# A change to a kernel

A Trainium2 kernel in raw Bass. Each change is traced through the code before it is run; then its result is given, and at the end why.

## The inputs

From the reference program:

~~~python
kernel_name = 'mk_perceiver_d2_seqx_r4_b8f390'
~~~

The reference program's inputs, by name, type and shape:

~~~text
x: float32 [16, 64, 256]
ctx_1024: float32 [16, 1601, 256]
mask_BxS_ik1: int32 [16, 64]
L0_xattn_Wq: float32 [256, 256]
L0_xattn_bq: float32 [256]
L0_xattn_Wk: float32 [256, 256]
L0_xattn_bk: float32 [256]
L0_xattn_Wv: float32 [256, 256]
L0_xattn_bv: float32 [256]
L0_xattn_Wfc: float32 [256, 256]
L0_xattn_bfc: float32 [256]
L0_attn_W_DQ: float32 [128, 16]
L0_attn_W_UQ: float32 [16, 128]
L0_attn_W_DKV: float32 [256, 16]
L0_attn_W_UKV: float32 [32, 256]
L0_attn_W_QR: float32 [64, 16]
L0_attn_W_KR: float32 [64, 16]
L0_attn_W_O: float32 [16, 16]
L0_attn_q_norm_w: float32 [16]
L0_attn_k_norm_w: float32 [16]
L0_ffn_tile_sigs: float32 [8, 32]
L0_ffn_W: float32 [8, 256, 256]
L0_ffn_b: float32 [8, 256]
L1_xattn_Wq: float32 [256, 256]
L1_xattn_bq: float32 [256]
L1_xattn_Wk: float32 [256, 256]
L1_xattn_bk: float32 [256]
L1_xattn_Wv: float32 [256, 256]
L1_xattn_bv: float32 [256]
L1_attn_W_in: float32 [2056, 256]
L1_attn_conv_w: float32 [512, 1, 4]
L1_attn_conv_b: float32 [512]
L1_attn_A_log: float32 [8, 64]
L1_attn_D: float32 [8]
L1_attn_dt_bias: float32 [8]
L1_attn_W_out: float32 [256, 512]
L1_ffn_gate_w: float32 [64, 256]
L1_ffn_gate_bias: float32 [64]
L1_ffn_We_gate: float32 [64, 256, 128]
L1_ffn_We_up: float32 [64, 256, 128]
L1_ffn_We_down: float32 [64, 128, 256]
L1_ffn_Ws_gate: float32 [256, 128]
L1_ffn_Ws_up: float32 [256, 128]
L1_ffn_Ws_down: float32 [128, 256]
~~~

## The kernel

This version passes the check below. Parts that the changes do not touch are left out, as marked.

~~~python
import math
from contextlib import ExitStack
import numpy as np
import concourse.bass as bass
from concourse import mybir
F32 = mybir.dt.float32
I32 = mybir.dt.int32
BF16 = mybir.dt.bfloat16
ALU = mybir.AluOpType
ACT = mybir.ActivationFunctionType
AX = mybir.AxisListType.X
ds = bass.ds
P = 128
B, S, D = 16, 64, 256
T = B * S
NT = T // P
DH = D // P
NK = 1601
KC = NK // P
# ... lines 20 to 24 left out
NH, DS = 8, 64
CI = NH * DS // P
LV = 6
# ... lines 28 to 32 left out
def bc(ap, axis, n):
    shape = list(ap.shape)
    shape.insert(axis, n)
    return ap.unsqueeze(axis).broadcast_to(shape)
def wait(eng, sem, value):
    if isinstance(value, int) and value <= 0:
        return
    eng.wait_ge(sem, value)
def perceiver(nc, a, out):
    with ExitStack() as ctx:
        def sb(name, shape, dt=F32, own=ctx, side="left"):
            return own.enter_context(nc.sbuf_tensor(name, shape, dt, side=side))
        def sem(name):
            return ctx.enter_context(nc.semaphore(name))
        ps = ctx.enter_context(nc.psum_tensor("ps", [P, 8, 512], F32))
# ... lines 48 to 93 left out
        def ln_scalar(act, r):
            for j in range(NT):
                act.wait_ge(s_tr, r * NT + j + 1)
                nc.scalar.copy(xnT[:, :, j * P:(j + 1) * P],
# ... lines 98 to 124 left out
        class Weights:
            def __init__(self, own, s, side="left"):
                self.own, self.s, self.loads, self.side = own, s, [], side
            def put(self, name, shape, src, dt=F32):
                t = sb("w_" + name, shape, dt, own=self.own, side=self.side)
                self.loads.append((t[:], src, self.s))
                return t
            def plain(self, name, src, dt=F32):
                return self.put(name, list(a[src].shape), a[src], dt)
            def rows(self, name, src):
                n = a[src].shape[0] // P
                return self.put(name, [P, n, a[src].shape[1]], a[src].rearrange("(h p) e -> p h e", h=n))
            def on_all(self, name, src):
                return self.put(name, [P, a[src].shape[0]], a[src].partition_broadcast(P))
        def issue(eng, loads):
            for dst, src, s in loads:
                eng.dma_start(dst, src).then_inc(s, 16)
# ... lines 142 to 197 left out
        def context_buffers(l, own):
            return (sb(l + "ctxN", [P, 2, 2, NC_, D], own=own, side="right"),
                    sb(l + "ctxT", [P, 2, 2, DH, NK], own=own, side="right"))
# ... lines 201 to 206 left out
        def cross_attention(l, weights, masked, bufs, sync_first, sync_second):
# ... lines 208 to 211 left out
            p0 = r * NT
# ... lines 213 to 217 left out
            own = lambda name, shape, dt=F32: sb(l + name, shape, dt, own=st)
# ... lines 219 to 236 left out
            def pe_constants(pe, n, bank):
                for j in range(4):
                    for h in range(DH):
                        mm = pe.matmul(ps[:, bank, j:j + 1], QT[:, h, (4 * n + j) * P:(4 * n + j + 1) * P], bk[:, h:h + 1],
# ... lines 241 to 247 left out
            def vec_carried(dve, n, banks):
                for e in range(DH):
                    dve.wait_ge(s_q2mm, 4 * r + 2 * n + e + 1)
                    dst = Q2T[:, e, n * 512:(n + 1) * 512]
                    if masked:
                        ins = nc.vector.tensor_tensor(dst, ps[:, banks[e], :], w["maskf"][:, n * 512:(n + 1) * 512], ALU.mult)
                    else:
                        ins = nc.vector.tensor_copy(dst, ps[:, banks[e], :])
                    ins.then_inc(s_q2, 1)
            def vec_constants(dve, n, bank):
                dve.wait_ge(s_qb, 2 * r + n + 1)
                tiles = slice(4 * n, 4 * n + 4)
                if masked:
                    nc.vector.scalar_tensor_tensor(rowc[:, tiles], ps[:, bank, 0:4], 1.0 / 16, w["maskcf"][:, tiles],
# ... lines 262 to 265 left out
                else:
                    nc.vector.tensor_scalar(rowc[:, tiles], ps[:, bank, 0:4], 1.0 / 16, None, ALU.mult).then_inc(s_rc, 1)
# ... lines 268 to 272 left out
            UT = own("UT", [P, 2, DH, P])
# ... lines 274 to 280 left out
            with nc.Block(no_gpsimd_drain=True) as block:
                def pe_scores(pe, p, u, q):
                    wait(pe, s_qc, (p + p0) + 1)
                    pe.wait_ge(s_ctxT[u], q * 16 + rt + 16)
                    wait(pe, s_ex, (p + p0))
# ... lines 286 to 292 left out
                def pe_transposes(pe, p, u):
                    pe.wait_ge(s_ex, (p + p0) + 1)
                    for g, (c0, c1) in enumerate(groups):
                        if g < 2:
                            wait(pe, s_pca if g == 0 else s_pcv, 2 * (p + p0))
                        else:
                            pe.wait_ge(s_pca if g == 2 else s_pcv, 2 * (p + p0) + 1)
                        for c in range(c0, c1):
                            k = P if c < KC else KR
                            src = prob[:, u, c:KC * P:KC] if c < KC else prob[:, u, KC * P:NK]
                            mm = pe.transpose(ps[0:k, 4 + g % 2, (c - c0) * P:(c - c0 + 1) * P], src, ident[:])
                        mm.then_inc(s_pt, 1)
                def pe_pv(pe, p, u, q):
                    pe.wait_ge(s_pca, 2 * (p + p0) + 2)
                    pe.wait_ge(s_pcv, 2 * (p + p0) + 2)
                    pe.wait_ge(s_ctx[u], q * 32 + rr + 32)
                    wait(pe, s_un, (p + p0))
                    if not (isinstance(p, int) and p < 2):
                        pe.wait_ge(s_res, p + p0 - 1)
# ... lines 312 to 317 left out
                def pe_ut(pe, p, u):
                    pe.wait_ge(s_un, (p + p0) + 1)
                    wait(pe, s_uc, (p + p0))
# ... lines 321 to 335 left out
                def pe_out(pe, p, u):
                    if masked:
                        pe.wait_ge(s_v, p + 1)
                    else:
                        pe.wait_ge(s_uc, p + p0 + 1)
                    src, ww = (vT, w["wfc"]) if masked else (UT, wv)
                    for h in range(DH):
                        mm = pe.matmul(ps[:, 6, D:2 * D], src[:, u, h, :], ww[:, h, :], start=h == 0, stop=h == DH - 1)
                    mm.then_inc(s_omm, 1)
                @block.tensor
                def _(pe):
# ... lines 347 to 383 left out
                    pe.wait_ge(s_res, p0 + NT - 1)
                    pe_out(pe, NT - 1, 1)
                def vec_max(dve, p, u):
                    dve.wait_ge(s_sc, (p + p0) + 1)
# ... lines 388 to 392 left out
                def copy_group(eng, op, p, u, g, s):
                    c0, c1 = groups[g]
                    eng.wait_ge(s_pt, 4 * (p + p0) + g + 1)
                    if not (isinstance(p, int) and p < 2):
                        wait(eng, s_pv, (p + p0) - 1)
# ... lines 398 to 400 left out
                def vec_norm(dve, p, u):
                    dve.wait_ge(s_pv, (p + p0) + 1)
                    if not (isinstance(p, int) and p < 2):
                        wait(dve, s_ut, (p + p0) - 1)
# ... lines 405 to 407 left out
                def vec_residual(dve, p):
                    dve.wait_ge(s_omm, p + p0 + 1)
# ... lines 410 to 447 left out
                def act_exp(act, p, u):
                    act.wait_ge(s_mx, (p + p0) + 1)
                    if not (isinstance(p, int) and p < 2):
                        wait(act, s_pt, 4 * (p + p0) - 4)
                        wait(act, s_un, (p + p0) - 1)
                    nc.scalar.activation(prob[:, u, :], ps[:, 0:4, :].rearrange("p a n -> p (a n)")[:, 0:NK], ACT.Exp,
                                         bias=nb[:, u:u + 1], scale=1.0 / 16, accum_out=ssum[:, u:u + 1]).then_inc(s_ex, 1)
                def act_ut(act, p, u):
                    act.wait_ge(s_ut, p + p0 + 1)
                    nc.scalar.copy(UT[:, u, :, :], ps[:, 7, 0:D].rearrange("p (h t) -> p h t", h=DH)).then_inc(s_uc, 1)
                def act_v(act, p, u):
                    if masked:
# ... lines 460 to 462 left out
                        for e in range(DH):
                            ins = nc.scalar.activation(vT[:, u, e, :], ps[:, 7, D + e * P:D + (e + 1) * P], ACT.Identity,
                                                       bias=bv[:, e:e + 1])
                        ins.then_inc(s_v, 1)
                @block.scalar
                def _(act):
# ... lines 469 to 473 left out
                    copy_group(act, nc.scalar.copy, 0, 0, 0, s_pca)
                    copy_group(act, nc.scalar.copy, 0, 0, 2, s_pca)
                    def step(p, u):
# ... lines 477 to 479 left out
                        copy_group(act, nc.scalar.copy, p, u, 0, s_pca)
                        copy_group(act, nc.scalar.copy, p, u, 2, s_pca)
# ... lines 482 to 492 left out
                def _(pool):
                    def load_q(p, u):
                        if not (isinstance(p, int) and p < 2):
                            wait(pool, s_sc, (p + p0) - 1)
# ... lines 497 to 510 left out
                def _(sp):
                    def step(p, u, last=False):
                        if not last:
                            sp.wait_ge(s_sc, (p + p0) + 1)
                            load_columns(sp, p + 2, u, ctxT, s_ctxT)
                        if not (isinstance(p, int) and p < 1):
                            sp.wait_ge(s_pv, (p + p0))
# ... lines 518 to 540 left out
        def latent_and_ffn(w, x1):
# ... lines 542 to 562 left out
            def norm_and_composites():
                with ExitStack() as st:
                    own = lambda name, shape, dt=F32: sb("la_" + name, shape, dt, own=st)
# ... lines 566 to 579 left out
                    def tensor(pe):
                        pe.wait_ge(s_lw, n_lw)
                        def tiled(x):
                            return bc(x, 1, 8)
# ... lines 584 to 599 left out
                    def vector_first(dve):
                        dve.wait_ge(s_lw, n_lw)
                        dve.wait_ge(s_vc, 1)
                        nc.vector.tensor_copy(wvc[:], bc(ps[0:HD0, 7, 0:HD0], 1, 8)).then_inc(s_vcc, 1)
# ... lines 604 to 607 left out
                        nc.vector.tensor_copy(hsum[:], bc(c_head[:], 1, 4))
# ... lines 609 to 612 left out
                        for i, x in enumerate((w["qn"], w["kn"])):
                            nc.vector.tensor_tensor(wpick[:, i, :, :], ident[:].rearrange("p (x d) -> p x d", d=16), bc(x[:], 1, 8), ALU.mult)
                        dve.drain()
                        nc.vector.tensor_copy(hpad[:, :, 0:8], bc(c_head[:], 1, 4)).then_inc(s_hp, 1)
# ... lines 617 to 620 left out
                        nc.vector.tensor_tensor(bd[:], ps[:, 4, 0:3 * P].rearrange("p (i e) -> p i e", i=3), bc(c_bd[:], 1, 3), ALU.mult)
                        nc.vector.tensor_tensor(bdv[:], ps[:, 6, 0:P], c_bd[:], ALU.mult)
                        nc.vector.tensor_copy(hsel[:], ps[:, 6, P:2 * P])
                    def vector_last(dve):
# ... lines 625 to 628 left out
                        nc.vector.tensor_tensor(order[:], sc, bc(top[:], 1, NTILE), ALU.is_equal)
                        dve.drain()
                        nc.vector.tensor_tensor(order[:], order[:], bc(rank[:], 2, S), ALU.mult)
# ... lines 632 to 634 left out
                        nc.vector.tensor_tensor(sel[:], order[:], bc(top[:], 1, NTILE), ALU.is_equal)
                        dve.drain()
                        nc.vector.tensor_copy(sel2[:], bc(sel[0:1, :, :], 2, 2))
                    layer_norm(tensor=tensor, vector=vector_first, vector_end=vector_last)
            def latent_attention():
                st = ExitStack()
                own = lambda name, shape, dt=F32: sb("la_" + name, shape, dt, own=st)
                HT = T // 2
# ... lines 643 to 651 left out
                s_ev = sem("la_projection_copied")
# ... lines 653 to 664 left out
                with nc.Block(no_gpsimd_drain=True) as block:
# ... lines 666 to 669 left out
                    def _(pe):
                        def project(n, x):
                            bank = (first_banks, second_banks)[n][x]
# ... lines 673 to 675 left out
                            pe.matmul(ps[:, bank, :], bd[:, i, :], xnT[:, h, n * HT:(n + 1) * HT], start=True, stop=True).then_inc(s_pj, 1)
                        def sums(n):
                            pe.wait_ge(s_sq, 4 * n + 4)
                            bank = 4 if n == 0 else 7
                            if n == 1:
                                pe.wait_ge(s_ev, 7)
                            for x in range(4):
                                mm = pe.matmul(ps[32 * x:32 * x + 32, bank, :], hsum[:].rearrange("p a x -> p (a x)"), sq[:, x, :], start=True, stop=True)
                            mm.then_inc(s_ss, 1)
                        def spread_roots(n):
                            pe.wait_ge(s_rs, n + 1)
                            if n == 0:
                                pe.wait_ge(s_ev, 4)
# ... lines 689 to 693 left out
                        def rotary(n):
                            if n == 0:
                                pe.wait_ge(s_ev, 6)
# ... lines 697 to 701 left out
                        def values(j):
                            if j < 2:
                                pe.wait_ge(s_ev, 8)
                                pe.wait_ge(s_rt, 2)
                            wait(pe, s_vz, 2 * (j - 1))
                            for b in range(2):
                                for h in range(DH):
                                    for par in range(2):
                                        mm = pe.matmul(ps[64 * par:64 * par + 64, 4 + 3 * (j % 2), (b * DH + h) * 64:(b * DH + h + 1) * 64],
                                                       xnT[:, h, (2 * j + b) * S:(2 * j + b + 1) * S],
                                                       bdv[:].rearrange("p (x r d) -> p x r d", r=2, d=16)[:, :, par, :], start=True, stop=True)
# ... lines 713 to 729 left out
                    def _(act):
                        def take(n, x):
                            bank = (first_banks, second_banks)[n][x]
# ... lines 733 to 735 left out
                            nc.scalar.activation(sq[:, x, :], ps[:, bank, :], ACT.Square).then_inc(s_sq, 1)
                            if n == 1:
                                act.wait_ge(s_nm0, x + 1)
                            nc.scalar.activation(raw[:, x, :], ps[:, bank, :], ACT.Copy, scale=nwcol[:, x % 2:x % 2 + 1]).then_inc(s_ev, 1)
                        def root(n):
                            act.wait_ge(s_ss, n + 1)
                            nc.scalar.activation(rms[:, n, :], ps[:, 4 if n == 0 else 7, :], ACT.Sqrt, bias=epscol[:, 0:1], scale=1.0 / HD0).then_inc(s_rt, 1)
                        def spread(n, h):
                            act.wait_ge(s_kn, 2 * n + h + 1)
                            for e in range(4):
                                ins = nc.scalar.activation(kz[:, h, e, n * HT:(n + 1) * HT], kn[:, h, :], ACT.Copy, scale=hmask[:, e:e + 1])
                            ins.then_inc(s_kz, 1)
# ... lines 748 to 757 left out
                    def _(dve):
# ... lines 759 to 761 left out
                        def scale(n):
                            dve.wait_ge(s_rb, n + 1)
                            dve.wait_ge(s_ev, 4 * n + 4)
# ... lines 765 to 773 left out
                        def value_blocks(j):
# ... lines 775 to 777 left out
                            for par in range(2):
                                r = slice(64 * par, 64 * par + 64)
                                nc.vector.tensor_copy(vz[r, 2 * j:2 * j + 2, :, 17 * par:17 * par + 16].rearrange("p b h d -> p (b h) d"),
# ... lines 781 to 783 left out
                        scale(0)
# ... lines 785 to 787 left out
                        scale(1)
# ... lines 789 to 811 left out
                with nc.Block(no_gpsimd_drain=True) as block:
# ... lines 813 to 820 left out
                    def _(pe):
                        def scores(j):
                            u = j % 2
                            wait(pe, s_sb, j - 1)
                            for h in range(DH):
                                for b in range(2):
                                    tk = slice((2 * j + b) * S, (2 * j + b + 1) * S)
                                    for r in range(2):
                                        rows = slice(64 * r, 64 * r + 64)
                                        dst = ps[64 * b:64 * b + 64, 2 * u + r, h * 4 * S:(h + 1) * 4 * S]
                                        pe.matmul(dst, identb[rows, rows], bc(causalb[rows, :], 1, 4), start=True, stop=False)
                                        mm = pe.matmul(dst, qn[rows, h, tk], kz[rows, h, :, tk], start=False, stop=True)
# ... lines 833 to 860 left out
                    def _(dve):
                        def soft(j):
# ... lines 863 to 868 left out
                            nc.vector.tensor_tensor(sm[:, u, :, :, :, :].rearrange("p r h e k -> p (r h e) k"), sc, bc(mx[:, u, :], 2, S),
                                                    ALU.subtract).then_inc(s_sb, 1)
                        def norm(j):
# ... lines 872 to 877 left out
                            nc.vector.tensor_tensor(av[:, u, :, :], o[:, :, 0:HD0], bc(rden[:, u, :], 2, HD0), ALU.mult).then_inc(s_nm, 1)
# ... lines 879 to 884 left out
                    def _(act):
                        for j in range(NT):
                            u = j % 2
                            act.wait_ge(s_sb, j + 1)
                            nc.scalar.activation(sm[:, u, :, :, :, :].rearrange("p r h e k -> p (r h e k)"),
                                                 sm[:, u, :, :, :, :].rearrange("p r h e k -> p (r h e k)"), ACT.Exp,
                                                 scale=float(HD0) ** -0.5).then_inc(s_ex, 1)
                            wait(act, s_av, j - 1)
                            for g in range(2):
                                act.wait_ge(s_pt, 2 * j + g + 1)
                                nc.scalar.copy(pT[:, u, 4 * g:4 * g + 4, :],
                                               ps[:, 4 + g, :].rearrange("p (i t) -> p i t", i=4)).then_inc(s_pc, 1)
                st.close()
            def routed_ffn(first):
# ... lines 899 to 903 left out
                with nc.Block(no_gpsimd_drain=True) as block:
# ... lines 905 to 907 left out
                    def mask(eng, e, h, t):
                        wait(eng, s_mm, t - 1)
                        e.tensor_tensor(xm[:, t % 2, h, :].rearrange("p (b s) -> p b s", s=S), xnT[:, h, :].rearrange("p (b s) -> p b s", s=S),
                                        bc(sel[:, t, :], 1, B), ALU.mult).then_inc(s_m[h], 1)
                    @block.gpsimd
                    def _(pool):
                        for t in range(NTILE):
                            mask(pool, nc.gpsimd, 1, t)
# ... lines 916 to 930 left out
                    def _(dve):
                        for t in range(NTILE):
                            mask(dve, nc.vector, 0, t)
# ... lines 934 to 953 left out
        def weights_mixer(st):
            W = Weights(st, sem("mixer_weights_loaded"))
            w = dict(win=W.rows("win", "L1_attn_W_inT"), wdt=W.rows("wdt", "L1_attn_W_dtT"), wout=W.rows("wout", "L1_attn_W_outT"),
                     cw=W.plain("cw", "L1_attn_conv"), cb=W.plain("cb", "L1_attn_conv_b"), al=W.plain("al", "L1_attn_A_log"),
                     dcol=W.put("dcol", [P, CI], a["L1_attn_D2"][0].partition_broadcast(P)),
                     dcol2=W.put("dcol2", [P, CI], a["L1_attn_D2"][1].partition_broadcast(P)),
# ... lines 960 to 962 left out
        def state_space(w, sync_first):
            st = ExitStack()
            own = lambda name, shape, dt=F32: sb("ss_" + name, shape, dt, own=st)
            win, wdt, wout, cw, cb, al, dcol, dcol2, dtb, c_sel, c_lvl = (
                w[k] for k in ("win", "wdt", "wout", "cw", "cb", "al", "dcol", "dcol2", "dtb", "c_sel", "c_lvl"))
            s_w, n_w = w["loaded"], w["loads"]
            layer_norm()
            xi = own("xi", [P, CI, B, S + 3])
            xc = own("xc", [P, CI, T])
            sz = own("sz", [P, CI, T])
            bT = own("bT", [P, CI, T])
            cT = own("cT", [P, CI, T])
            dt = own("dt", [P, (NT + 3) * NH])
            tmp = own("tmp", [P, 8, NT * NH])
            aneg = own("aneg", [P, CI])
# ... lines 978 to 984 stand in the diff
            segs = xn_flat[:, 0:2 * SEG].rearrange("p (g x) -> p g x", g=2)
            stage = [x.rearrange("p (j l t) -> p j l t", j=2, l=LV) for x in
                     (win[:].rearrange("p h e -> p (h e)")[:, 0:2 * SEG], win[:].rearrange("p h e -> p (h e)")[:, 2 * SEG:4 * SEG],
                      xn_flat[:, 0:2 * SEG], xnT[:].rearrange("p h t -> p (h t)")[:, 0:2 * SEG])]
            seg_rows = nc.dram_tensor("seg_rows", (NH, NT, SEG), F32).ap()
            s_pm = sem("ss_projected")
            s_ev = sem("ss_projection_copied")
            s_dtp = sem("ss_dt_product")
            s_dv = sem("ss_dt_vector_step")
            s_da = sem("ss_dt_scalar_step")
            s_a = sem("ss_A_exp")
# ... lines 996 to 1003 left out
            s_ld = [[sem(f"ss_segments_loaded{c}_{h}") for h in range(2)] for c in range(2)]
            s_lq = [sem(f"ss_segments_staged{q}") for q in range(4)]
            s_e = sem("ss_decay_ready")
            s_fl = sem("ss_left_factors")
            s_fr = sem("ss_right_factors")
            s_gz = sem("ss_G_cleared")
            s_g = sem("ss_pair_products")
            s_gi = sem("ss_G_begun")
            s_gr = sem("ss_G_ready")
            s_y = sem("ss_y_product")
            s_yd = sem("ss_y_plus_Dx")
            s_yz = sem("ss_y_gated")
# ... lines 1016 to 1025 stand in the diff
                    sync_first(sp)
                    for g in range(2):
                        sp.wait_ge(s_sc, g + 1)
                        for jj in range(4):
                            sp.dma_start(seg_rows[:, 4 * g + jj, :], segs[32 * jj:32 * jj + NH, g, :]).then_inc(s_st[g], 16)
                    for c in range(2):
                        for h in range(2):
                            if c == 0:
                                sp.wait_ge(s_st[h], 64)
                            for par in range(2):
                                sp.dma_start(dec[64 * par:64 * par + 64, c, 4 * h:4 * h + 4, :, :].rearrange("p j l t -> p (j l t)"),
                                             seg_rows[2 * c + par, 4 * h:4 * h + 4, :].rearrange("j x -> (j x)").partition_broadcast(64)
                                             ).then_inc(s_ld[c][h], 16)
                    sp.wait_ge(s_pm, 4 * CI)
                    for c in range(2, CI):
                        for q in range(4):
                            if c == 3:
                                sp.wait_ge(s_e, exps[1] + q + 1)
                            for par in range(2):
                                sp.dma_start(stage[q][64 * par:64 * par + 64].rearrange("p j l t -> p (j l t)"),
                                             seg_rows[2 * c + par, 2 * q:2 * q + 2, :].rearrange("j x -> (j x)").partition_broadcast(64)
                                             ).then_inc(s_lq[q], 16)
                @block.tensor
                def _(pe):
# ... lines 1050 to 1055 left out
                    def project(i):
                        wait(pe, s_ev, evicted[i])
# ... lines 1058 to 1067 left out
                    def segments(g):
                        pe.wait_ge(s_ev, g + 1)
# ... lines 1070 to 1074 left out
                                               c_sel[:, a_ * 3 * P:(a_ + 1) * 3 * P], start=True, stop=True)
                        mm.then_inc(s_sg, 1)
                    def turn(j):
                        if j == 0:
                            pe.wait_ge(s_ev, 10)
                            pe.wait_ge(s_cs, CI)
                        wait(pe, s_xd, j - 3)
                        for c in range(CI):
                            mm = pe.transpose(ps[:, 4 + j % 4, c * P:(c + 1) * P], xc[:, c, j * P:(j + 1) * P], ident[:])
                        mm.then_inc(s_xt, 1)
                    def pairs(k):
                        c, j = k // NT, k % NT
# ... lines 1087 to 1133 stand in the diff
                    segments(0)
                    segments(1)
                    for i in range(4, 12):
                        project(i)
                    for i in range(12, 16):
                        project(i)
# ... lines 1140 to 1150 stand in the diff
                    nc.scalar.activation(aneg[:], al[:], ACT.Exp).then_inc(s_a, 1)
                    act.wait_ge(s_dv, 1)
                    nc.scalar.activation(tmp[:, 2, :], tmp[:, 1, :], ACT.Exp, scale=-1.0).then_inc(s_da, 1)
                    act.wait_ge(s_dv, 2)
                    nc.scalar.activation(tmp[:, 4, :], tmp[:, 3, :], ACT.Ln).then_inc(s_da, 1)
                    def evict(i):
                        act.wait_ge(s_pm, i + 1)
                        src = ps[:, 2 * slot[i]:2 * slot[i] + 2, :].rearrange("p a n -> p (a n)")
                        m = columns[i]
                        c = m % CI
                        if m < CI:
                            nc.scalar.copy(xi[:, c, :, 3:S + 3], src.rearrange("p (b s) -> p b s", s=S)).then_inc(s_ev, 1)
                        elif m < 2 * CI:
                            nc.scalar.activation(sz[:, c, :], src, ACT.Silu).then_inc(s_ev, 1)
                        else:
                            nc.scalar.copy((bT if m < 3 * CI else cT)[:, c, :], src).then_inc(s_ev, 1)
                    def decay_half(c, h):
                        act.wait_ge(s_ld[c][h], 32)
# ... lines 1169 to 1183 stand in the diff
                    decay_half(0, 1)
                    evict(9)
                    evict(10)
                    for c in range(CI):
                        act.wait_ge(s_cv, c + 1)
# ... lines 1189 to 1201 stand in the diff
                        w = 32 >> l
                        f = dec[:, c % 2, 4 * h:4 * h + 4, l, :].rearrange("p j (k r w) -> p j k r w", r=2, w=w)[:, :, :, side, :]
                        g = src[:, c, 4 * h * P:(4 * h + 4) * P].rearrange("p (j k r w) -> p j k r w", j=4, r=2, w=w)[:, :, :, side, :]
                        e.tensor_tensor(f, f, g, ALU.mult).then_inc(s, 1)
                @block.gpsimd
                def _(pool):
                    for c in range(CI):
                        for h in range(2):
                            if c == 0:
                                pool.wait_ge(s_ev, 9)
                            factors(pool, nc.gpsimd, c, h, 1, cT, s_fr)
                        if c >= 2:
                            pool.wait_ge(s_yd, 2 * (c - 1))
                            nc.gpsimd.tensor_tensor(yT[:, c - 2, :], yT[:, c - 2, :], sz[:, c - 2, :], ALU.mult).then_inc(s_yz, 1)
                    for c in range(CI - 2, CI):
                        pool.wait_ge(s_yd, 2 * (c + 1))
                        nc.gpsimd.tensor_tensor(yT[:, c, :], yT[:, c, :], sz[:, c, :], ALU.mult).then_inc(s_yz, 1)
                    pool.wait_ge(s_yz, CI)
                @block.vector
                def _(dve):
# ... lines 1222 to 1226 left out
                    nc.vector.tensor_scalar(aneg[:], aneg[:], -1.0, None, ALU.mult)
                    dve.wait_ge(s_dtp, 1)
                    v, av, e, u, lnu, d, z, q = (tmp[:, i, :] for i in range(8))
                    nc.vector.tensor_tensor(v.rearrange("p (j n) -> p j n", n=NH), ps[:, 6, 0:NT * NH].rearrange("p (j n) -> p j n", n=NH),
                                            bc(dtb[:], 1, NT), ALU.add)
# ... lines 1232 to 1252 left out
                    dve.drain()
                    nc.vector.tensor_tensor(dt[:, 0:NT * NH], q, v, ALU.add).then_inc(s_dt, 1)
                    dve.drain()
                    def convolve(c):
                        dve.wait_ge(s_ev, c + 1)
                        acc = xc[:, c, :].rearrange("p (b s) -> p b s", s=S)
                        nc.vector.tensor_scalar(acc, xi[:, c, :, 3:S + 3], cw[:, 4 * c + 3:4 * c + 4], cb[:, c:c + 1], ALU.mult, ALU.add)
                        for k in range(3):
                            dve.drain()
                            last = nc.vector.scalar_tensor_tensor(acc, xi[:, c, :, k:k + S], cw[:, 4 * c + k:4 * c + k + 1], acc,
                                                                  ALU.mult, ALU.add)
                        last.then_inc(s_cv, 1)
# ... lines 1265 to 1286 stand in the diff
                    copy_segments(1)
                    for c in range(1, CI):
                        convolve(c)
                    dve.wait_ge(s_ev, 5)
                    for h in range(2):
                        factors(dve, nc.vector, 0, h, 0, bT, s_fl)
                    for j in range(NT):
                        dve.wait_ge(s_xt, j + 1)
                        nc.vector.tensor_tensor(xdt[:, j, :].rearrange("p (n d) -> p n d", d=DS),
# ... lines 1296 to 1312 stand in the diff
                @block.tensor
                def _(pe):
                    for j in range(NT):
                        for c in range(CI):
                            mm = pe.matmul(ps[:, j, 0:D], yT[:, c, j * P:(j + 1) * P], wout[:, c, :], start=c == 0, stop=c == CI - 1)
                        mm.then_inc(s_o, 1)
                @block.vector
                def _(dve):
                    for j in range(NT):
                        dve.wait_ge(s_o, j + 1)
                        nc.vector.tensor_tensor(xt[:, j, :], xt[:, j, :], ps[:, j, 0:D], ALU.add)
            st.close()
# ... lines 1325 to 1332 left out
        def experts(w):
            st = ExitStack()
            own = lambda name, shape, dt=F32: sb("moe_" + name, shape, dt, own=st)
# ... lines 1336 to 1366 left out
            tiles = own("tiles", [P, E])
# ... lines 1368 to 1392 left out
            with nc.Block(no_gpsimd_drain=True) as block:
# ... lines 1394 to 1432 left out
                def _(act):
                    act.wait_ge(s_gp, 1)
                    nc.scalar.activation(sg[:].rearrange("p j e -> p (j e)"), ps[:, 0, :], ACT.Exp, scale=-1.0).then_inc(s_ge, 1)
                    for j in range(NT + 2):
                        if j < NT:
                            act.wait_ge(s_gu2, j + 1)
                            wait(act, s_hh2, j - 1)
                            nc.scalar.copy(up[:, j % 2, :], ps[:, 4 + j % 2, FE:2 * FE])
                            nc.scalar.activation(hs[:, j % 2, :], ps[:, 4 + j % 2, 0:FE], ACT.Silu).then_inc(s_si2, 1)
                        if 1 <= j < NT + 1:
                            act.wait_ge(s_ht2, j)
                            wait(act, s_dn2, j - 2)
                            nc.scalar.copy(hT[:, (j - 1) % 2, :], ps[:, 6, 0:P]).then_inc(s_hc2, 1)
                        if j >= 2:
                            act.wait_ge(s_dn2, j - 1)
                            wait(act, s_ya2, j - 3)
                            nc.scalar.copy(ysh[:, j % 2, :], ps[:, 7, 0:D]).then_inc(s_yc2, 1)
# ... lines 1450 to 1461 left out
                def _(dve):
# ... lines 1463 to 1476 left out
                    nc.vector.tensor_tensor(sc[:], sg[:], bc(gb[:], 1, NT), ALU.add)
# ... lines 1478 to 1481 left out
                    for a_, w in ((0, 2), (4, 1)):
                        l, r_, o = slice(a_, a_ + w), slice(a_ + w, a_ + 2 * w), slice(a_ + 2 * w, a_ + 3 * w)
# ... lines 1484 to 1492 left out
                    nc.vector.tensor_tensor(cmp[:], bc(gs[:], 2, G), bc(gs[:], 3, G), ALU.is_gt)
                    nc.vector.tensor_tensor(eq[:], bc(gs[:], 2, G), bc(gs[:], 3, G), ALU.is_equal)
                    dve.drain()
                    nc.vector.tensor_tensor(eq[:].rearrange("p j g h -> p j (g h)"), eq[:].rearrange("p j g h -> p j (g h)"),
                                            bc(c_lt[:], 1, NT), ALU.mult)
# ... lines 1498 to 1506 left out
                    nc.vector.tensor_tensor(sc8, sc8, bc(gmask[:], 2, 8), ALU.mult)
                    dve.drain()
                    nc.vector.tensor_tensor(sc8, sc8, bc(goff[:], 2, 8), ALU.add)
# ... lines 1510 to 1529 left out
                    nc.vector.tensor_tensor(cwt[:], cwt[:], bc(tot[:], 2, E), ALU.mult)
                    dve.wait_ge(s_ct, 1)
                    cnt = cmp[:].rearrange("p j g h -> p (j g) h")
                    nc.vector.tensor_tensor(cnt, bc(ps[:, 2, 0:E], 2, 8), bc(c_first[:, 0:8], 1, E), ALU.is_gt)
# ... lines 1534 to 1548 left out
                    nc.vector.tensor_tensor(slot1[:], ps[:, 1, :].rearrange("p (j e) -> p j e", e=E), bc(first[:], 1, NT), ALU.add)
# ... lines 1550 to 1610 left out
            with nc.Block(no_gpsimd_drain=True) as block:
# ... lines 1612 to 1639 left out
                def _(dve):
                    def weight_of(k):
                        nc.vector.tensor_tensor(pick[:], slot1[:], bc(slots8[:, :, k], 2, E), ALU.is_equal)
# ... lines 1643 to 1672 left out
                def _(act):
                    def step(n, m, g, live):
# ... lines 1675 to 1679 left out
                        if live(1):
# ... lines 1681 to 1684 left out
                            nc.scalar.copy(ysb[:, a4, :], ps[:, 4 + a2, 0:D]).then_inc(s_yc, 1)
# ... lines 1686 to 1723 left out
            with nc.Block(no_gpsimd_drain=True) as block:
# ... lines 1725 to 1743 left out
                def _(act):
                    for j in range(1, NT, 2):
                        for k in range(8):
                            ins = nc.scalar.activation(diag[:, j // 2, k, :], ident[:], ACT.Copy, scale=w8[:, j, k:k + 1])
                        ins.then_inc(s_dg, 1)
# ... lines 1749 to 1753 left out
                def _(dve):
                    for j in range(NT):
                        if j % 2 == 0:
                            dve.wait_ge(s_yg[j % RING], 16 * (j // RING + 1))
                            y = yg[:, j % RING, :].rearrange("p (k d) -> p k d", k=8)
                            for k in range(8):
                                ins = nc.vector.scalar_tensor_tensor(xt[:, j, :], y[:, k, :], w8[:, j, k:k + 1], xt[:, j, :], ALU.mult, ALU.add)
                                dve.drain()
                        else:
                            dve.wait_ge(s_ws, j // 2 + 1)
                            ins = nc.vector.tensor_tensor(xt[:, j, :], xt[:, j, :], ps[:, j // 2, 0:D], ALU.add)
                        ins.then_inc(s_ya, 1)
# ... lines 1766 to 1802 left out
def _constants():
# ... lines 1804 to 1810 left out
    ang = pos * np.exp(np.arange(0, 32, 2, dtype=f) * f(-math.log(10000.0) / 32))
    table = np.zeros((S, 32), f)
    table[:, 0::2], table[:, 1::2] = np.sin(ang), np.cos(ang)
    same = r[:, None] // S == r[None, :] // S
    tr, tc = (r % S)[:, None], (r % S)[None, :]
    seg, lvl = [], []
    for l in range(LV):
# ... lines 1818 to 1829 left out
    c["c_col"] = r.astype(f)[:, None].copy()
    c["c_before"] = (r[:, None] < r[None, :]).astype(f)
    tile, row = np.broadcast_to(np.arange(NT), (P, NT)), np.broadcast_to(r[:, None], (P, NT))
# ... lines 1833 to 1837 left out
def _arrays(inputs):
# ... lines 1839 to 1842 left out
    def T_(name, new):
        lay[new] = np.ascontiguousarray(np.swapaxes(t[name], -1, -2))
# ... lines 1845 to 1861 left out
    heads = w_in[:, 2 * NH * DS:].reshape(D, NH, 2 * DS + 1)
    lay["L1_attn_W_inT"] = np.ascontiguousarray(np.concatenate(
        [w_in[:, :2 * NH * DS], heads[:, :, :DS].reshape(D, -1), heads[:, :, DS:2 * DS].reshape(D, -1)], 1))
    lay["L1_attn_W_dtT"] = np.ascontiguousarray(heads[:, :, 2 * DS])
    lay["L1_attn_conv"] = np.ascontiguousarray(t["L1_attn_conv_w"].reshape(CI, P, 4).transpose(1, 0, 2)).reshape(P, CI * 4)
    lay["L1_attn_conv_b"] = column(t["L1_attn_conv_b"])
    lay["L1_attn_A_log"] = column(t["L1_attn_A_log"].reshape(-1))
    lay["L1_attn_D2"] = np.ascontiguousarray(t["L1_attn_D"].reshape(CI, 2).T)
# ... lines 1870 to 1881 left out
def kernel(**inputs):
# ... lines 1883 to 1886 left out
    args = {k: nc.dram_tensor(k, v.shape, mybir.dt.from_np(v.dtype), kind="ExternalInput").ap() for k, v in arrays.items()}
# ... lines 1888 to 1891 left out
~~~

## The check

Each version is built for the chip and then run in the instruction-level simulator with its race detector on. The run must end, and the outputs must be finite and agree with the reference within bounds. A version can fail by a data race, a semaphore race, a deadlock, NaN or inf, wrong values, a read of memory that it has not written, or a refusal by the build. The simulator fills memory that was never written with NaN and refuses most reads of bytes that still belong to an earlier tile.

## Change 1, to the kernel above

~~~diff
--- before.py
+++ after.py
@@ -978,7 +978,14 @@
             xdt = own("xdt", [P, NT, NH * DS])
             SEG = LV * P
             dec = own("dec", [P, 2, NT, LV, P])
-            gm = own("gm", [P, 3, 2, S])
+            gm = own("gm", [P, 2, 4, S])
+            PC = 4 * S
+            DIAG, WHOLE = 2 * S, 3 * S
+            flat = ps[:].rearrange("p k n -> p (k n)")
+            def two_pairs(g):
+                return flat[:, g % 3 * 4 * PC:(g % 3 + 1) * 4 * PC].rearrange("p (x n) -> p x n", x=4)
+            def later_half(x, l):
+                return x.rearrange("... (q side n) -> ... q side n", side=2, n=32 >> l)[..., 1, :]
             chosen = c_lvl[:].bitcast(I32)
             yT = xi[:].rearrange("p c b s -> p (c b s)")[:, 0:CI * T].rearrange("p (c t) -> p c t", c=CI)
             xn_flat = xn[:].rearrange("p j d -> p (j d)")
@@ -1016,10 +1023,10 @@
             columns = [0, 1, 2, 3, 8, 9, 10, 11, 12, 13, 14, 15, 4, 5, 6, 7]
             slot = [0, 1, 2, 3, 2, 3, 0, 1, 2, 3, 0, 1, 0, 1, 0, 1]
             evicted = [0, 0, 0, 0, 3, 4, 0, 0, 5, 6, 7, 8, 11, 12, 13, 14]
-            exps = [2, 4, 8, 12]
-            pair_banks = (4, 6, 0)
+            exps = [2, 6, 10, 14]
+            GROUPS = CI * NT // 2
             def exps_for(c, h):
-                return (exps[c - 1] if c else 0) + (h + 1) * (1 if c < 2 else 2)
+                return (exps[c - 1] if c else 0) + (h + 1) * (2 if c else 1)
             with nc.Block(no_gpsimd_drain=True) as block:
                 @block.sync
                 def _(sp):
@@ -1087,47 +1094,47 @@
                         if j % 4 == 0:
                             pe.wait_ge(s_fl, LV * (2 * c + j // 4 + 1))
                             pe.wait_ge(s_fr, LV * (2 * c + j // 4 + 1))
-                        if k == 0:
-                            pe.wait_ge(s_gz, 2)
-                        wait(pe, s_gr, k - 2)
-                        bank = pair_banks[k % 3]
-                        w = 32
-                        for b in range(2):
-                            t0 = b * S
-                            for par in range(2):
-                                r = slice(64 * par, 64 * par + 64)
-                                f, g = dec[r, c % 2, j, 0, :], dec[r, c % 2, j, 0, :]
-                                pe.matmul(ps[64 * b:64 * b + 32, bank + par, 5 * S + 32:6 * S], f[:, t0:t0 + 32], g[:, t0 + 32:t0 + 64],
-                                          start=True, stop=True)
-                        for q in range(2):
-                            for b in range(2):
-                                t0 = b * S + 32 * q
-                                for par in range(2):
-                                    r = slice(64 * par, 64 * par + 64)
-                                    f = dec[r, c % 2, j, 1, :]
-                                    pe.matmul(ps[64 * b + 32 * q:64 * b + 32 * q + 16, bank + par, 5 * S + 32 * q + 16:5 * S + 32 * q + 32],
-                                              f[:, t0:t0 + 16], f[:, t0 + 16:t0 + 32], start=True, stop=True)
+                        if k in (0, 2, 4):
+                            pe.wait_ge(s_gz, k // 2 + 1)
+                        if k % 2 == 0:
+                            wait(pe, s_gr, k // 2 - 2)
+                        def product(par, p0, p1, at, f, g):
+                            bank, col = k // 2 % 3 * 2 + par, k % 2 * PC + at
+                            dst = ps[p0:p1, bank, col:col + math.prod(g.shape[1:])]
+                            return pe.matmul(dst, f, g, start=True, stop=True)
+                        for l in range(2):
+                            w = 32 >> l
+                            for q in range(1 << l):
+                                for b in range(2):
+                                    t0 = b * S + 2 * w * q
+                                    for par in range(2):
+                                        f = dec[64 * par:64 * par + 64, c % 2, j, l, :]
+                                        product(par, t0, t0 + w, WHOLE + 2 * w * q + w, f[:, t0:t0 + w], f[:, t0 + w:t0 + 2 * w])
                         for l in range(2, LV + 1):
                             for b in range(2):
                                 t0 = b * S
                                 for par in range(2):
                                     r = slice(64 * par, 64 * par + 64)
                                     if l < LV:
-                                        f = g = dec[r, c % 2, j, l, t0:t0 + S]
+                                        f = dec[r, c % 2, j, l, t0:t0 + S]
+                                        mm = product(par, t0, t0 + S, (l - 2) * S // 2, f, later_half(f, l))
                                     else:
                                         f, g = bT[r, c, j * P + t0:j * P + t0 + S], cT[r, c, j * P + t0:j * P + t0 + S]
-                                    mm = pe.matmul(ps[64 * b:64 * b + 64, bank + par, (l - 2) * S:(l - 1) * S], f, g, start=True, stop=True)
-                        mm.then_inc(s_g, 1)
-                    def apply(k):
-                        c, j = k // NT, k % NT
-                        pe.wait_ge(s_gr, k + 1)
+                                        mm = product(par, t0, t0 + S, DIAG, f, g)
+                        if k % 2 == 1:
+                            mm.then_inc(s_g, 1)
+                    def apply(g):
+                        c = 2 * g // NT
+                        pe.wait_ge(s_gr, g + 1)
                         wait(pe, s_yd, 2 * c)
-                        for b in range(2):
-                            for par in range(2):
-                                n = 2 * c + par
-                                r = slice(64 * b, 64 * b + 64)
-                                mm = pe.matmul(ps[64 * par:64 * par + 64, 2 + b, j * S:(j + 1) * S], xdt[r, j, n * DS:(n + 1) * DS],
-                                               gm[r, k % 3, par, :], start=True, stop=True)
+                        for k in (2 * g, 2 * g + 1):
+                            j = k % NT
+                            for b in range(2):
+                                for par in range(2):
+                                    n = 2 * c + par
+                                    r = slice(64 * b, 64 * b + 64)
+                                    mm = pe.matmul(ps[64 * par:64 * par + 64, 6 + b, j * S:(j + 1) * S], xdt[r, j, n * DS:(n + 1) * DS],
+                                                   gm[r, g % 2, par * 2 + k % 2, :], start=True, stop=True)
                         mm.then_inc(s_y, 1)
                     for i in range(4):
                         project(i)
@@ -1140,11 +1147,12 @@
                         turn(2 * (i - 12))
                         turn(2 * (i - 12) + 1)
                     pe.wait_ge(s_ev, 16)
-                    for k in range(CI * NT):
-                        pairs(k)
-                        if k >= 1:
-                            apply(k - 1)
-                    apply(CI * NT - 1)
+                    for g in range(GROUPS):
+                        pairs(2 * g)
+                        pairs(2 * g + 1)
+                        if g >= 1:
+                            apply(g - 1)
+                    apply(GROUPS - 1)
                 @block.scalar
                 def _(act):
                     act.wait_ge(s_w, n_w)
@@ -1169,15 +1177,19 @@
                         x = dec[:, c, 4 * h:4 * h + 4, :, :].rearrange("p j l t -> p (j l t)")
                         nc.scalar.activation(x, x, ACT.Exp, scale=aneg[:, c:c + 1]).then_inc(s_e, 1)
                     def decay_quarter(c, q):
-                        act.wait_ge(s_lq[q], 32 * (c - 1))
-                        act.wait_ge(s_g, (c - 1) * NT)
-                        nc.scalar.activation(dec[:, c % 2, 2 * q:2 * q + 2, :, :].rearrange("p j l t -> p (j l t)"),
-                                             stage[q].rearrange("p j l t -> p (j l t)"), ACT.Exp, scale=aneg[:, c:c + 1]).then_inc(s_e, 1)
-                    def begin(k):
-                        act.wait_ge(s_g, k + 1)
-                        wait(act, s_y, k - 2)
-                        bank = pair_banks[k % 3]
-                        nc.scalar.copy(gm[:, k % 3, :, :], ps[:, bank:bank + 2, 5 * S:6 * S]).then_inc(s_gi, 1)
+                        dst = dec[:, c % 2, 2 * q:2 * q + 2, :, :].rearrange("p j l t -> p (j l t)")
+                        if c == 1:
+                            act.wait_ge(s_ld[1][q // 2], 32)
+                            src = dst
+                        else:
+                            act.wait_ge(s_lq[q], 32 * (c - 1))
+                            act.wait_ge(s_g, (c - 1) * NT // 2)
+                            src = stage[q].rearrange("p j l t -> p (j l t)")
+                        nc.scalar.activation(dst, src, ACT.Exp, scale=aneg[:, c:c + 1]).then_inc(s_e, 1)
+                    def begin(g):
+                        act.wait_ge(s_g, g + 1)
+                        wait(act, s_y, g - 1)
+                        nc.scalar.copy(gm[:, g % 2, :, :], two_pairs(g)[:, :, WHOLE:PC]).then_inc(s_gi, 1)
                     for i in range(9):
                         evict(i)
                     decay_half(0, 0)
@@ -1189,13 +1201,12 @@
                         nc.scalar.activation(xc[:, c, :], xc[:, c, :], ACT.Silu).then_inc(s_cs, 1)
                     for i in range(11, 16):
                         evict(i)
-                    decay_half(1, 0)
-                    decay_half(1, 1)
-                    for k in range(CI * NT):
-                        c, j = k // NT, k % NT
-                        begin(k)
-                        if 1 <= c < CI - 1 and j < 4:
-                            decay_quarter(c + 1, j)
+                    for g in range(GROUPS):
+                        c, x = 2 * g // NT, g % (NT // 2)
+                        begin(g)
+                        if c < CI - 1:
+                            for q in ((0, 1), (2,), (3,), ())[x]:
+                                decay_quarter(c + 1, q)
                 def factors(eng, e, c, h, side, src, s, levels=range(LV)):
                     eng.wait_ge(s_e, exps_for(c, h))
                     for l in levels:
@@ -1265,22 +1276,24 @@
                     def copy_segments(g):
                         dve.wait_ge(s_sg, g + 1)
                         nc.vector.tensor_copy(segs[:, g, :].rearrange("p (a x) -> p a x", a=2), ps[:, 2 * g:2 * g + 2, 0:3 * P]).then_inc(s_sc, 1)
-                    def gather(k):
-                        dve.wait_ge(s_gi, k + 1)
-                        bank = pair_banks[k % 3]
+                    def gather(g):
+                        dve.wait_ge(s_gi, g + 1)
                         for l in range(2, LV + 1):
                             if l > 2:
                                 dve.drain()
-                            ins = nc.vector.copy_predicated(gm[:, k % 3, :, :], bc(chosen[:, l * S:(l + 1) * S], 1, 2),
-                                                            ps[:, bank:bank + 2, (l - 2) * S:(l - 1) * S])
+                            new, old, mask = two_pairs(g)[:, :, DIAG:DIAG + S], gm[:, g % 2, :, :], chosen[:, l * S:(l + 1) * S]
+                            if l < LV:
+                                new = two_pairs(g)[:, :, (l - 2) * S // 2:(l - 1) * S // 2].rearrange("p x (q n) -> p x q n", n=32 >> l)
+                                old, mask = later_half(old, l), later_half(mask, l)
+                            ins = nc.vector.copy_predicated(old, bc(mask, 1, 4), new)
                         ins.then_inc(s_gr, 1)
                     def finish(c):
-                        dve.wait_ge(s_y, NT * (c + 1))
+                        dve.wait_ge(s_y, NT // 2 * (c + 1))
                         for b in range(2):
                             def half(t):
                                 return t.rearrange("p (j b s) -> p j b s", b=2, s=S)[:, :, b, :]
                             nc.vector.scalar_tensor_tensor(half(yT[:, c, :]), half(xc[:, c, :]), dcol[:, c:c + 1],
-                                                           ps[:, 2 + b, :].rearrange("p (j s) -> p j s", s=S), ALU.mult, ALU.add
+                                                           ps[:, 6 + b, :].rearrange("p (j s) -> p j s", s=S), ALU.mult, ALU.add
                                                            ).then_inc(s_yd, 1)
                     convolve(0)
                     copy_segments(0)
@@ -1296,17 +1309,17 @@
                                                 ps[:, 4 + j % 4, :].rearrange("p (n d) -> p n d", d=DS),
                                                 bc(dt[:, j * NH:(j + 1) * NH], 2, DS), ALU.mult).then_inc(s_xd, 1)
                     dve.drain()
-                    nc.vector.memset(ps[:, 4:8, 5 * S:6 * S], 0.0).then_inc(s_gz, 1)
-                    dve.wait_ge(s_ev, 15)
-                    nc.vector.memset(ps[:, 0:2, 5 * S:6 * S], 0.0).then_inc(s_gz, 1)
-                    for k in range(CI * NT):
-                        c, j = k // NT, k % NT
-                        gather(k)
-                        if j == 0 and c >= 1:
+                    dve.wait_ge(s_ev, 16)
+                    for g in range(3):
+                        nc.vector.memset(two_pairs(g)[:, :, WHOLE:PC], 0.0).then_inc(s_gz, 1)
+                    for g in range(GROUPS):
+                        c, x = 2 * g // NT, g % (NT // 2)
+                        gather(g)
+                        if x == 0 and c >= 1:
                             finish(c - 1)
-                        if c + 1 < CI and j >= 2:
-                            h, x = (j - 2) // 3, (j - 2) % 3
-                            factors(dve, nc.vector, c + 1, h, 0, bT, s_fl, range(2 * x, 2 * x + 2))
+                        if c + 1 < CI and x >= 1:
+                            for h, levels in (((0, range(0, 4)),), ((0, range(4, 6)), (1, range(0, 2))), ((1, range(2, 6)),))[x - 1]:
+                                factors(dve, nc.vector, c + 1, h, 0, bT, s_fl, levels)
                     finish(CI - 1)
             s_o = sem("ss_out_product")
             with nc.Block(no_gpsimd_drain=True) as block:
~~~

### Trace

1. Hunks in order.
- Buffers: `gm` goes from `[P, 3, 2, S]` to `[P, 2, 4, S]`. PC=256, DIAG=128, WHOLE=192, plus the views `two_pairs` and `later_half`.
- Constants: `exps` becomes [2, 6, 10, 14], GROUPS=16, and `exps_for` changes; `pair_banks` goes.
- PE: `pairs` writes banks 0-5 through `product`. `apply` takes a group and writes banks 6-7. s_g, s_gr and s_y now count groups, and s_gz counts to 3.
- PE main loop runs over groups.
- ACT: `decay_quarter` also serves c=1; `begin` takes a group; both `decay_half(1, ...)` calls go.
- DVE: `gather`, `finish`, the memsets and the schedule of `factors` change.

2. Does the PSUM layout agree between writer and readers? `product` uses bank `k // 2 % 3 * 2 + par` and column `k % 2 * PC + at`. `two_pairs(g)` takes 1024 floats from `g % 3 * 1024`, which is two banks split into x=4 pieces of 256. Piece x is therefore par*2 + k%2, and `apply` reads `gm[r, g % 2, par * 2 + k % 2, :]`. For k=7: g=3, banks 0 and 1, column 256, x=1 or 3. These agree.
Within a piece, levels 2..5 start at 0, 32, 64 and 96, each 32 wide. The diagonal product is at 128-191 and the whole strip at 192-255. Nothing overlaps, and no output crosses a bank.

3. Are the matmul shapes right? For l=0, w=32: rows t0..t0+31 and columns 224-255. For l=1, w=16: q=0 gives columns 208-223, and q=1 gives rows starting 32 further and columns 240-255. These are the removed code's blocks. For l=2, `later_half` of a [64,64] slice with n=8 gives [64,4,8], product 32. For l=5, n=1 gives [64,32,1], again 32. A 2-D output with a 3-D moving operand already stands in `pe.matmul(dst, identb[rows, rows], bc(causalb[rows, :], 1, 4), ...)`. Output start partitions are 0, 32, 64 and 96, which are legal column tiles.
Different row tiles of one tiling mode may not write one bank × quadrant together: `pairs` uses rows 64*par with bank +par, and `apply` uses rows 64*b with bank 6+b. Row tiles stay in separate banks.

4. Can `start=True` harm a neighbour in the shared bank? The Trainium skill's PSUM page says `first_mm` clears bits over the bank and quadrants, not data. Every product is complete in one matmul, so no partial sum exists to lose, and the zeros from the memset remain as data. No later matmul lands on the strip's zero parts: only the l=0 and l=1 blocks enter columns 192-255.

5. Who empties banks before the memsets? Projections end in slots 0,1,0,1 (banks 0-3), and `dve.wait_ge(s_ev, 16)` covers all evictions. Banks 4 and 5 last held transposes j=4 and j=5, which DVE itself read in the xdt loop; `dve.drain()` follows. PE waits `s_gz` 1, 2, 3 at k=0, 2, 4, so each bank pair is written only after its own memset. Does waiting for 16 form a cycle? Eviction 15 needs project(15). PE reaches it through turns up to 5, which need s_xd up to 2 from the xdt loop standing before this wait. No cycle.

6. Rotation of PSUM groups. At k=6, PE waits s_gr 1, that is, gather(0) finished, before rewriting banks 0-1; begin(0) preceded it through s_gi. At g=8 (k=16) it waits s_gr 6, gather(5), and 5%3 = 8%3 = 2. At g=15 it waits 13, gather(12). Within a group PE increments s_g only after the odd pair's last matmul, and PE matmuls complete in order. ACT reads a group after that, DVE after ACT. No two engines share a bank unordered.

7. Rotation of `gm`. begin(g) waits s_y g-1: at g=2 that is 1, apply(0), whose increment stands after both k trips. At g=15 it is 14, apply(13). apply(g) waits s_gr g+1. PE order is pairs 0, pairs 1, apply 0, pairs 2, apply 1, pairs 3 (needs gather 0). begin(2) needs apply(0), already ahead in PE's queue. Two slots suffice without a cycle.

8. Banks 6-7. Transposes j=6 and 7 sat there; apply(0) waits for gather(0), behind the drained xdt loop. finish(0) at g=4 waits s_y 4; apply(3) issues after pairs of group 4 and needs only s_gr 4. apply(4) waits s_yd 2, which finish(0) supplies. At the end finish(3) waits 16, and apply(15) is the last. Eight j of 64 columns fill each bank, two j per group over four groups.

9. Decay counts. c=0 gives s_e 1 and 2. Quarters of c=1 give 3..6, c=2 gives 7..10, c=3 gives 11..14. `exps_for(1,0)`=4, `(1,1)`=6, `(3,1)`=14. The SP wait `exps[1] + q + 1` is 7..10, exactly the reads of stage q for c=2. For c=1 the load wait `s_ld[1][q // 2]` is 32, both DMAs, and the exponent is in place in dec slot 1, untouched before.
For c=2, slot 0 is overwritten after `s_g` reaches 4, groups 0-3 done. For c=3 it is 8, groups 4-7 done. PE's reads, and the factor writes that PE waited for, are behind these counts. `s_lq` 32 and 64 match two loads per round, the second issued only after the first was consumed.

10. Factor schedule on DVE. At x=1 levels 0-3 of h=0; at x=2 levels 4-5 then 0-1 of h=1; at x=3 levels 2-5. That is six per half in order, so s_fl 6*(2c+j//4+1) means what PE assumes. At x=2 DVE needs the fourth quarter, which ACT issues after begin(4c+2); that begin depends on s_g and on apply(4c), neither of which needs those factors. Pool factors c=3 after s_yd 2, and finish(0) at g=4 supplies this long before group 12. No cycle here.

11. Is the gather complete and legal? For l=2, data is [P,4,4,8], `old` is [P,4,4,8], and the mask is [P,4,8] broadcast to [P,4,4,8]: three free dims each, one PSUM input. For l=5 it is [P,4,32,1]. For l=6 all are [P,4,64]. Every column read was written on all 128 partitions by both b, and `gm` starts fully copied by `begin`. Drains separate successive predicated writes.
Would halving the columns drop selected elements? A level-l product pairs an earlier-half row with a later-half column, as the factors' `side` split and the l=0 blocks show, so selected columns lie in the later half; the lines building `c_lvl` are left out. Support for "..." in `rearrange` is not visible either.

12. Space and names: `gm` grows by 512 bytes per partition; the total cannot be formed. `math` is imported, and no printed remainder uses `pair_banks`. `ps` flattening across banks appears in passing reads.

13. Weighing: no fault was found in order, counts or shapes. The riskiest new access is the double-buffered `gm` rewrite, closed by `wait(act, s_y, g - 1)`, with the moved output banks closed by `wait(pe, s_yd, 2 * c)`. What remains open is the builder's treatment of the ellipsis and the 3-D predicated copy. The forecast is a pass.

Verdict before the run: it passes the check (chance of passing: 87 in 100).

### Result

The version passed the check. It also gave the right result on a Trainium2 chip.

## Why change 1 passed

A near version failed with a data race:

~~~text
PsumBankConflict: PSUM bank conflict (core 0): PE WRITE(ps) and the earlier PE WRITE(ps) both use PSUM bank 0, partitions 0-31, and nothing orders them: the earlier instruction is PE instruction #1825 and engine PE is only synchronized with PE instructions through #1812. PSUM collision: two Tensor Engine matmuls from different row tiles (stationary operands at SBUF partitions 0 and 64, tiling mode 64x64) write the same PSUM bank quadrant (partitions 0-63 and 0-63) without ordering. The PE array runs different row tiles of one tiling mode concurrently; on trn2 this is NRT error 1004 (PSUM_COLLISION) at 4 or more fp32 columns per matmul and silently wrong sums at 1-2 columns.
[cut]
~~~

From that version to this one (the hunks that bear on the fault; 5 others are left out):

~~~diff
--- before.py
+++ after.py
@@ -980,9 +980,11 @@
             dec = own("dec", [P, 2, NT, LV, P])
             gm = own("gm", [P, 2, 4, S])
-            LEVELS = LV - 1
-            PC = (LEVELS + 1) * S
+            PC = 4 * S
+            DIAG, WHOLE = 2 * S, 3 * S
             flat = ps[:].rearrange("p k n -> p (k n)")
-            in_bank = lambda at: (at // 512, at % 512)
-            two_pairs = lambda g: flat[:, g % 2 * 4 * PC:(g % 2 + 1) * 4 * PC].rearrange("p (x n) -> p x n", x=4)
+            def two_pairs(g):
+                return flat[:, g % 3 * 4 * PC:(g % 3 + 1) * 4 * PC].rearrange("p (x n) -> p x n", x=4)
+            def later_half(x, l):
+                return x.rearrange("... (q side n) -> ... q side n", side=2, n=32 >> l)[..., 1, :]
             chosen = c_lvl[:].bitcast(I32)
             yT = xi[:].rearrange("p c b s -> p (c b s)")[:, 0:CI * T].rearrange("p (c t) -> p c t", c=CI)
@@ -1093,11 +1095,12 @@
                             pe.wait_ge(s_fl, LV * (2 * c + j // 4 + 1))
                             pe.wait_ge(s_fr, LV * (2 * c + j // 4 + 1))
-                        if k in (0, 2):
+                        if k in (0, 2, 4):
                             pe.wait_ge(s_gz, k // 2 + 1)
                         if k % 2 == 0:
-                            wait(pe, s_gr, k // 2 - 1)
+                            wait(pe, s_gr, k // 2 - 2)
                         def product(par, p0, p1, at, f, g):
-                            bank, col = in_bank((k % 4 * 2 + par) * PC + at)
-                            return pe.matmul(ps[p0:p1, bank, col:col + g.shape[-1]], f, g, start=True, stop=True)
+                            bank, col = k // 2 % 3 * 2 + par, k % 2 * PC + at
+                            dst = ps[p0:p1, bank, col:col + math.prod(g.shape[1:])]
+                            return pe.matmul(dst, f, g, start=True, stop=True)
                         for l in range(2):
                             w = 32 >> l
@@ -1131,5 +1135,5 @@
                                     r = slice(64 * b, 64 * b + 64)
                                     mm = pe.matmul(ps[64 * par:64 * par + 64, 6 + b, j * S:(j + 1) * S], xdt[r, j, n * DS:(n + 1) * DS],
-                                                   gm[r, g % 2, k % 2 * 2 + par, :], start=True, stop=True)
+                                                   gm[r, g % 2, par * 2 + k % 2, :], start=True, stop=True)
                         mm.then_inc(s_y, 1)
                     for i in range(4):
~~~

The easiest thing to break is packing two pairs into shared PSUM banks. The `par` products use stationary rows `64 * par`, which are two row tiles. The PSUM page says different row tiles may not access one bank at once, and the message applies this to one bank quadrant.

The near version placed its products by `in_bank((k % 4 * 2 + par) * PC + at)`, with PC = 6 * 64 = 384. At k=0 the piece of `par` 0 begins at element 0 and that of `par` 1 at element 384, so both begin in bank 0. The near version's calls to `product` are not printed; if level 2 stood first in a piece, as in the kernel before the change, its two products fall there. For b=0 both write partitions 0-63 in 64x64 mode. That is likely the refused pair, since the message gives only #1825 for the earlier one. If the strip followed the five level products, as it did there, levels 0 and 1 did not clash at k=0: `par` 1's strip would start at 384 + 320 = 704, in bank 1.

Here `bank, col = k // 2 % 3 * 2 + par, k % 2 * PC + at` makes `par` choose the bank and `k % 2` the half of it, so the two row tiles never share one. Halving the columns brings PC to 256, so two pieces fill a bank exactly. `gm[r, g % 2, par * 2 + k % 2, :]` follows the new order. The kernel before the change used `bank + par`, the same separation. In `apply`, `6 + b` matches rows `64 * b`.

The trace in hindsight. Step 3 decided it: "`pairs` uses rows 64*par with bank +par, and `apply` uses rows 64*b with bank 6+b", whose first part is the separation the near version lacked. Step 13 names the `gm` rewrite as the riskiest access instead; the near run shows the row tiles were the risk to rank first. Recounting confirms the waits: `s_gr` 1, 6 and 13 at groups 3, 8 and 15, `s_y` 14 at begin(15), and `s_e` 7 to 10 for stage reuse.

Steps 11 to 13 left open the ellipsis in `rearrange`, the predicated copy with three free dims, the unseen `c_lvl` lines and the space total. The pass settles that the build accepts the first two and that space suffices, and that the later-half selection gives right values on the inputs checked.

To carry over. When matmul outputs are repacked into shared PSUM banks, work out the bank of every product from the flat offset and check that products of one tiling mode whose stationary operands start at different row tiles never fall in one bank quadrant without ordering.
